# A change to a kernel

A Trainium2 kernel in raw Bass. Each change is traced through the code before it is run; then its result is given, and at the end why.

## The inputs

From the reference program:

~~~python
kernel_name = 'mk_conv_seq_d1_conv_nhwc256_r4_7c1208'
~~~

The reference program's inputs, by name, type and shape:

~~~text
x: float32 [32, 56, 56, 64]
L0_conv_norm1_w: float32 [64]
L0_conv_norm1_b: float32 [64]
L0_conv_qkv_w: float32 [192, 64]
L0_conv_proj_w: float32 [64, 64]
L0_conv_proj_b: float32 [64]
L0_conv_cpb_w1: float32 [128, 2]
L0_conv_cpb_b1: float32 [128]
L0_conv_cpb_w2: float32 [8, 128]
L0_conv_h_times: float32 []
L0_conv_pow_para: float32 []
L0_conv_ws_scalar: float32 []
L0_conv_ws_scalar2: float32 []
L0_conv_norm2_w: float32 [64]
L0_conv_norm2_b: float32 [64]
L0_conv_fc1_w: float32 [256, 64]
L0_conv_fc1_b: float32 [256]
L0_conv_fc2_w: float32 [64, 256]
L0_conv_fc2_b: float32 [64]
~~~

## The kernel

This version passes the check below.

~~~python
from contextlib import ExitStack
import numpy as np
import concourse.bass as bass
from concourse import mybir
F32 = mybir.dt.float32
F16 = mybir.dt.float16
ACT = mybir.ActivationFunctionType
ALU = mybir.AluOpType
AX_X = mybir.AxisListType.X
WIN = 7
N = WIN * WIN
SHIFT = 3
HEADS = 8
D = 8
C = HEADS * D
HID = 4 * C
PAIRS = 4
W0 = 64
R = W0 + N
RM = R + 8
T = PAIRS * 2 * N
UP = 2 * PAIRS
UT = 2 * T
HT = UT // 2
HK = HEADS * N
SPAN = 2 * WIN - 1
KEYS = N - 1
BIAS = 2 * KEYS
HALF = KEYS // 2
VC = 2 * D + 2
EPS = 1e-5
U = 8
NVEC = 23 + SPAN
NWT = 768
RING = 4
LAG = 4
FIRST = 7
def swin_block(nc, x, c_vec, c_weights, c_projb, c_keys, c_diag, c_shift, out):
    NSB = x.shape[0]
    ctx = ExitStack()
    with ctx:
        def sb(name, shape, dt=F32):
            return ctx.enter_context(nc.sbuf_tensor(name, shape, dt))
        def ps(name, shape):
            return ctx.enter_context(nc.psum_tensor(name, shape, F32))
        def sem(name):
            return ctx.enter_context(nc.semaphore(name))
        vec = sb("vec", [128, NVEC])
        weights = sb("weights", [128, NWT])
        diag = sb("diag", [RM, 2 * 4, N], F16)
        shiftw = sb("shiftw", [RM, 4, 3, N], F16)
        projb = sb("projb", [R, C])
        n1w, n1b, n2w, n2b, fc2b, lopart, cpbb1 = (vec[:, n:n + 1] for n in range(7))
        b1 = vec[:, 7:9]
        cpbw1 = vec[:, 9:11]
        cpbw2 = vec[:, 11:11 + HEADS]
        scal = vec[:, 19:23]
        line = vec[:, 23:23 + SPAN]
        ident = weights[:, 0:128]
        wqk = weights[:, 128:256]
        wproj = weights[:, 256:320]
        w1 = weights[:, 320:576]
        wv = weights[:, 576:640].rearrange("c (e f) -> c e f", e=2)
        w2 = weights[:, 640:768].rearrange("k (a c) -> k a c", a=2)
        st = sb("st", [128, 12, 4])
        tab = sb("tab", [128, 8, SPAN])
        sides = sb("sides", [128, 2, SPAN])
        hidden = sb("hidden", [128, SPAN, SPAN])
        first = sb("first", [W0 + HEADS, N])
        heads = sb("heads", [W0 + HEADS, HALF, N])
        mhalf = sb("mhalf", [R, UP])
        bias_t = sb("bias_t", [BIAS, HEADS, N])
        bias_hi = sb("bias_hi", [BIAS, HEADS, N], F16)
        bias_rows = sb("bias_rows", [BIAS, HEADS, N], F16)
        xin = [sb(f"xin{r}", [R, UP, C]) for r in range(RING)]
        xres = [sb(f"xres{r}", [R, UP, C]) for r in range(RING)]
        sum1 = sb("sum1", [R, UP])
        y0 = sb("y0", [R, UP, C])
        sq1 = sb("sq1", [R, UP, C])
        ss1 = sb("ss1", [R, UP])
        veps1 = sb("veps1", [R, UP])
        rstd1 = sb("rstd1", [R, UP])
        y1 = sb("y1", [R, UP, C])
        yT = sb("yT", [2 * C, UT // 2])
        hl = sb("hl", [128, 2, 2, 2, T // 2], F16)
        qp = [[sb(f"qp{n}{b}", [128, HEADS, T], F16) for b in range(2)] for n in range(2)]
        kp = [[sb(f"kp{n}{b}", [128, HEADS, T], F16) for b in range(2)] for n in range(2)]
        vx = [sb(f"vx{r}", [R, 16, 4, VC]) for r in range(RING)]
        nm = [sb(f"nm{n}", [RM, 2 * 4], F16) for n in range(LAG)]
        nmd = [sb(f"nmd{n}", [RM, 2 * 4, N], F16) for n in range(LAG)]
        pT = [sb(f"pT{n}", [R, 2, 4, N]) for n in range(LAG)]
        rec = sb("rec", [R, 4 * PAIRS, 2])
        on = sb("on", [R, UP, C])
        oT = sb("oT", [2 * C, 4, R])
        sum2 = sb("sum2", [R, UP])
        z0 = sb("z0", [R, UP, C])
        sq2 = sb("sq2", [R, UP, C])
        ss2 = sb("ss2", [R, UP])
        veps2 = sb("veps2", [R, UP])
        rstd2 = sb("rstd2", [R, UP])
        z1 = sb("z1", [R, UP, C])
        zT = sb("zT", [2 * C, UT // 2])
        gl = sb("gl", [128, 2, 2, UT // 2])
        mT = sb("mT", [2 * C, UP, W0])
        res = [sb(f"res{r}", [R, UP * C]) for r in range(2)]
        parts = nc.dram_tensor("parts", [RING, 2, 2, 2, D, HEADS, T], F16, kind="Internal").ap()
        spread = nc.dram_tensor("spread", [HEADS, KEYS, N], F32, kind="Internal").ap()
        S = ps("S", [128, 512])
        ST = ps("ST", [128, 2, 512])
        O = ps("O", [128, 512])
        M = ps("M", [128, 4, 512])
        c_vec_in = sem("c_vec_in")
        c_weights_in = sem("c_weights_in")
        c_const_in = sem("c_const_in")
        c_keys_in = [[sem(f"c_keys_in{n}{b}") for b in range(2)] for n in range(2)]
        c_zero = sem("c_zero")
        c_blank = sem("c_blank")
        c_values = sem("c_values")
        c_chain = sem("c_chain")
        c_scaled = sem("c_scaled")
        c_act = sem("c_act")
        c_pool = sem("c_pool")
        c_tb = sem("c_tb")
        c_heads = sem("c_heads")
        c_spread = sem("c_spread")
        c_rows_in = sem("c_rows_in")
        c_bias = sem("c_bias")
        c_q = [[sem(f"c_q{n}{b}") for b in range(2)] for n in range(2)]
        s_x = [sem(f"s_x{r}") for r in range(RING)]
        s_sum1 = sem("s_sum1")
        s_y0 = sem("s_y0")
        s_sq1 = sem("s_sq1")
        s_ss1 = sem("s_ss1")
        s_ve1 = sem("s_ve1")
        s_rs1 = sem("s_rs1")
        s_y1 = sem("s_y1")
        s_xres = sem("s_xres")
        s_yTp = sem("s_yTp")
        s_yT = sem("s_yT")
        s_qk = sem("s_qk")
        s_hi = sem("s_hi")
        s_lo = sem("s_lo")
        s_parts = [sem(f"s_parts{b}") for b in range(2)]
        s_q = [[sem(f"s_q{n}{b}") for b in range(2)] for n in range(2)]
        s_vp = sem("s_vp")
        s_vx = sem("s_vx")
        s_sc = sem("s_sc")
        s_nm = sem("s_nm")
        s_nmd = sem("s_nmd")
        s_sh = sem("s_sh")
        s_e = sem("s_e")
        s_pv = sem("s_pv")
        s_rec = sem("s_rec")
        s_on = sem("s_on")
        s_oTp = sem("s_oTp")
        s_oT = sem("s_oT")
        s_pj = sem("s_pj")
        s_att = sem("s_att")
        s_sum2 = sem("s_sum2")
        s_z0 = sem("s_z0")
        s_sq2 = sem("s_sq2")
        s_ss2 = sem("s_ss2")
        s_ve2 = sem("s_ve2")
        s_rs2 = sem("s_rs2")
        s_z1 = sem("s_z1")
        s_zTp = sem("s_zTp")
        s_zT = sem("s_zT")
        s_f = sem("s_f")
        s_g = sem("s_g")
        s_m = sem("s_m")
        s_mT = sem("s_mT")
        s_mo = sem("s_mo")
        s_res = sem("s_res")
        s_out = [sem(f"s_out{r}") for r in range(2)]
        ZEROED = RING + 2
        BLANK = 3
        VALUES = 3 * RING
        C_EXP, C_BASE, C_HID = 2, 10, 19
        def on_chip(u):
            return not isinstance(u, int) or 0 <= u < NSB
        def later(u, k=1):
            return not isinstance(u, int) or u >= k
        def rounds(eng, body):
            for i in range(-3, FIRST):
                body(i, i % 4)
            last = FIRST + 4 * ((NSB - 3 - FIRST) // 4)
            with eng.Fori(FIRST, last - 3, 4) as i:
                for t in range(4):
                    body(i + t, (FIRST + t) % 4)
            for i in range(last, NSB + 4):
                body(i, i % 4)
        def at_unit(i, k, back):
            return i + (k - back) // U, (k - back) % U
        def loaded(u, r):
            return 8 * u + 32 - 8 * (r % RING)
        block = ctx.enter_context(nc.Block())
        @block.sync
        def _(sp):
            sp.dma_start(vec[:], c_vec).then_inc(c_vec_in, 16)
            def held(value):
                return value if isinstance(value, int) else sp.snap(value)
            def load(u, r):
                src, used = [x[u, w] for w in range(2)], held(u - RING + 1)
                if later(u, RING):
                    sp.wait_ge(s_xres, used)
                else:
                    sp.wait_ge(c_zero, u + 1)
                for w in range(2):
                    sp.dma_start(xin[r % RING][W0 * w:W0 * w + N], src[w]).then_inc(s_x[r % RING], 16)
            def store(u, r):
                dst, made = [out[u, w] for w in range(2)], held(u + 1)
                sp.wait_ge(s_res, made)
                for w in range(2):
                    sp.dma_start(dst[w], res[r % 2][W0 * w:W0 * w + N].rearrange("n (a c) -> n a c", c=C)
                                 ).then_inc(s_out[r % 2], 16)
            def write_parts(u, r):
                sp.wait_ge(s_lo, u + 1)
                for b in range(2):
                    for qk in range(2):
                        sp.dma_start(parts[r % RING, b, qk].rearrange("s d h t -> (d h) s t"),
                                     hl[C * qk:C * qk + C, :, b].rearrange("m s a t -> m s (a t)")).then_inc(s_parts[b], 16)
            def load_weights():
                sp.dma_start(weights[:], c_weights).then_inc(c_weights_in, 16)
            def load_constants():
                for dst, src in ((diag, c_diag), (shiftw, c_shift), (projb, c_projb)):
                    sp.dma_start(dst[:], src).then_inc(c_const_in, 16)
            def load_keys(n):
                for b in range(2):
                    sp.dma_start(kp[n][b][0:BIAS], c_keys).then_inc(c_keys_in[n][b], 16)
            def spread_bias():
                sp.wait_ge(c_heads, 3)
                for half in range(2):
                    sp.dma_start(spread[:, HALF * half:HALF * half + HALF], heads[W0 * half:W0 * half + HEADS]
                                 ).then_inc(c_spread, 16)
                sp.wait_ge(c_spread, 32)
                for half in range(2):
                    sp.dma_start(bias_t[KEYS * half:KEYS * half + KEYS], spread.rearrange("h k q -> k h q")
                                 ).then_inc(c_rows_in, 16)
            def read_parts(u, r, b):
                if b == 0 and later(u, 2):
                    sp.wait_ge(s_sh, U * u - U)
                sp.wait_ge(s_parts[b], 32 * u + 32)
                q, k, landed = qp[r % 2][b], kp[r % 2][b], s_q[r % 2][b]
                both = [parts[r % RING, b, qk].rearrange("s d h t -> (s d) h t") for qk in range(2)]
                sp.dma_start(q[BIAS:BIAS + 2 * D], both[0]).then_inc(landed, 16)
                sp.dma_start(k[BIAS:BIAS + 2 * D], both[1]).then_inc(landed, 16)
                sp.dma_start(q[BIAS + 2 * D:BIAS + 4 * D], both[0]).then_inc(landed, 16)
                sp.dma_start(k[BIAS + 2 * D:BIAS + 3 * D], parts[r % RING, b, 1, 1]).then_inc(landed, 16)
                sp.dma_start(k[BIAS + 3 * D:BIAS + 4 * D], parts[r % RING, b, 1, 0]).then_inc(landed, 16)
            def body(i, m):
                a, n, g = i + 1, i + 3, i - 4
                if on_chip(n):
                    load(n, m + 3)
                if isinstance(i, int) and i == -3:
                    load_weights()
                if isinstance(i, int) and i == -2:
                    load_constants()
                    load_keys(0)
                    spread_bias()
                if on_chip(g):
                    store(g, m)
                if on_chip(a):
                    write_parts(a, m + 1)
                    read_parts(a, m + 1, 0)
                    read_parts(a, m + 1, 1)
                if isinstance(i, int) and i == -1:
                    load_keys(1)
            rounds(sp, body)
            for r in range(2):
                sp.wait_ge(s_out[r], 16 * NSB)
        @block.gpsimd
        def _(pool):
            for r in range(RING):
                nc.gpsimd.memset(xin[r][:], 0.0).then_inc(c_zero, 1)
            nc.gpsimd.memset(mhalf[:], -0.5).then_inc(c_zero, 1)
            nc.gpsimd.memset(mT[:], 0.0).then_inc(c_zero, 1)
            def power_of_distance():
                pool.wait_ge(c_chain, C_BASE)
                nc.gpsimd.tensor_tensor(tab[:, 3, :], tab[:, 2, :], tab[:, 7, :], ALU.pow).then_inc(c_pool, 1)
            def blank_values(r):
                nc.gpsimd.memset(vx[r][:], 0.0).then_inc(c_values, 1)
                pool.wait_ge(c_values, 3 * r + 1)
                nc.gpsimd.memset(vx[r][0:N, :, :, 2 * D:2 * D + 1], 1.0).then_inc(c_values, 1)
                nc.gpsimd.memset(vx[r][W0:W0 + N, :, :, 2 * D + 1:2 * D + 2], 1.0).then_inc(c_values, 1)
                pool.wait_ge(c_values, 3 * r + 3)
            pool.wait_ge(c_zero, ZEROED)
            blank_values(0)
            blank_values(1)
            power_of_distance()
            def shift_rows(u, j):
                g = U * u + j
                pool.wait_ge(s_nm, g + 1)
                if later(u) or j >= LAG:
                    pool.wait_ge(s_sh, g + 1 - LAG)
                nc.gpsimd.tensor_tensor(nmd[j % LAG][:], diag[:], nm[j % LAG][:].unsqueeze(2).broadcast_to([RM, 2 * 4, N]),
                                        ALU.mult).then_inc(s_nmd, 1)
            def ln1_rstd(u):
                pool.wait_ge(s_ve1, u + 1)
                if later(u):
                    pool.wait_ge(s_y1, u)
                nc.gpsimd.tensor_tensor(rstd1[:], veps1[:], mhalf[:], ALU.pow).then_inc(s_rs1, 1)
            def ln1_rows(u):
                pool.wait_ge(s_rs1, u + 1)
                if later(u):
                    pool.wait_ge(s_yTp, u)
                nc.gpsimd.tensor_tensor(y1[:], y0[:], rstd1[:].unsqueeze(2).broadcast_to([R, UP, C]),
                                        ALU.mult).then_inc(s_y1, 1)
            def keep_residual(u, r):
                pool.wait_ge(s_x[r % RING], loaded(u, r))
                if later(u, RING):
                    pool.wait_ge(s_res, u - RING + 1)
                nc.gpsimd.tensor_tensor(xres[r % RING][:], xin[r % RING][:], projb[:].unsqueeze(1).broadcast_to([R, UP, C]),
                                        ALU.add).then_inc(s_xres, 1)
            def ln2_rstd(u):
                pool.wait_ge(s_ve2, u + 1)
                if later(u):
                    pool.wait_ge(s_z1, u)
                nc.gpsimd.tensor_tensor(rstd2[:], veps2[:], mhalf[:], ALU.pow).then_inc(s_rs2, 1)
            def ln2_rows(u):
                pool.wait_ge(s_rs2, u + 1)
                if later(u):
                    pool.wait_ge(s_zTp, u)
                nc.gpsimd.tensor_tensor(z1[:], z0[:], rstd2[:].unsqueeze(2).broadcast_to([R, UP, C]),
                                        ALU.mult).then_inc(s_z1, 1)
            def body(i, m):
                f, n, d = i + 2, i + 3, i - 2
                if isinstance(i, int) and i == 0:
                    blank_values(2)
                    blank_values(3)
                    pool.wait_ge(c_const_in, 48)
                for k in range(U):
                    if k == 0 and on_chip(i):
                        keep_residual(i, m)
                    if on_chip(i):
                        shift_rows(i, k)
                    if k == 1 and on_chip(f):
                        ln1_rows(f)
                    if k == 4 and on_chip(d):
                        ln2_rstd(d)
                        ln2_rows(d)
                    if k == 7 and on_chip(n):
                        ln1_rstd(n)
            rounds(pool, body)
        @block.scalar
        def _(act):
            act.wait_ge(c_vec_in, 16)
            act.wait_ge(c_chain, C_EXP)
            nc.scalar.activation(st[:, 1, :], st[:, 0, :], ACT.Exp, scale=-1.0).then_inc(c_act, 1)
            act.wait_ge(c_act, 1)
            nc.scalar.activation(st[:, 2, 0:3], st[:, 1, 0:3], ACT.Ln, bias=1.0).then_inc(c_act, 1)
            def place_bias(n, b):
                act.wait_ge(c_bias, 1)
                nc.scalar.activation(qp[n][b][0:BIAS].rearrange("p h (w q) -> p h w q", q=N),
                                     bias_rows[:].unsqueeze(2).broadcast_to([BIAS, HEADS, 8, N]), ACT.Copy).then_inc(c_q[n][b], 1)
            def square1(u):
                act.wait_ge(s_y0, u + 1)
                if later(u):
                    act.wait_ge(s_ss1, u)
                nc.scalar.activation(sq1[:], y0[:], ACT.Square).then_inc(s_sq1, 1)
            def high_parts(u):
                act.wait_ge(s_qk, u + 1)
                if later(u):
                    for b in range(2):
                        act.wait_ge(s_parts[b], 32 * u)
                nc.scalar.activation(hl[:, 0].rearrange("m b a t -> m a b t"),
                                     M[:, 0:2, 0:HT].rearrange("m a (b t) -> m a b t", b=2), ACT.Copy).then_inc(s_hi, 1)
            def place_v(u, r):
                act.wait_ge(s_vp, u + 1)
                if not later(u, RING):
                    act.wait_ge(c_values, 3 * u + 3)
                dst = vx[r % RING][:].rearrange("n s h f -> n (s h) f")
                for e in range(2):
                    rows = slice(W0 * e, W0 * e + N)
                    nc.scalar.activation(dst[rows, :, D * e:D * e + D].rearrange("n (a s) d -> n a s d", a=2),
                                         M[rows, 2:4, 0:256].rearrange("n a (s d) -> n a s d", d=D),
                                         ACT.Copy).then_inc(s_vx, 1)
            def exp(u, j):
                g = U * u + j
                act.wait_ge(s_sh, g + 1)
                if later(u) or j >= LAG:
                    act.wait_ge(s_pv, g + 1 - LAG)
                nc.scalar.activation(pT[j % LAG][:].rearrange("k w h q -> k (w h q)"), ST[0:R, j % 2, 0:HK],
                                     ACT.Exp).then_inc(s_e, 1)
            def evac_oT(u):
                act.wait_ge(s_oTp, u + 1)
                if later(u):
                    act.wait_ge(s_pj, u)
                nc.scalar.activation(oT[:], M[:, 3, :].rearrange("c (p r) -> c p r", p=4)[:, :, 0:R], ACT.Copy).then_inc(s_oT, 1)
            def square2(u):
                act.wait_ge(s_z0, u + 1)
                if later(u):
                    act.wait_ge(s_ss2, u)
                nc.scalar.activation(sq2[:], z0[:], ACT.Square).then_inc(s_sq2, 1)
            def gelu(u, c):
                act.wait_ge(s_f, 2 * u + 1 + c)
                if c == 0 and later(u):
                    act.wait_ge(s_m, u)
                nc.scalar.activation(gl[:, c], M[:, 2 * c:2 * c + 2, 0:HT], ACT.Gelu,
                                     bias=b1[:, c:c + 1]).then_inc(s_g, 1)
            def evac_m(u):
                act.wait_ge(s_m, u + 1)
                if later(u):
                    act.wait_ge(s_mo, u)
                nc.scalar.activation(mT[:, :, 0:N], M[:, 2, 0:HT].rearrange("c (w n) -> c w n", n=N),
                                     ACT.Identity, bias=fc2b[:, 0:1]).then_inc(s_mT, 1)
            def body(i, m):
                a, n, c, d, e = i + 1, i + 3, i - 1, i - 2, i - 3
                if isinstance(i, int) and i == 0:
                    place_bias(0, 1)
                    act.wait_ge(c_zero, ZEROED)
                for k in range(U):
                    if isinstance(i, int) and i == 0 and k in (5, 7):
                        place_bias(1, k // 7)
                    if k == 0 and on_chip(a):
                        high_parts(a)
                    if k == 1 and on_chip(a):
                        place_v(a, m + 1)
                    u, j = at_unit(i, k, 2)
                    if on_chip(u):
                        exp(u, j)
                    if k == 0 and on_chip(d):
                        square2(d)
                    if k == 2 and on_chip(e):
                        gelu(e, 0)
                        gelu(e, 1)
                    if k == 3 and on_chip(n):
                        square1(n)
                    if k == 4 and on_chip(c):
                        evac_oT(c)
                    if k == 5 and on_chip(e):
                        evac_m(e)
            rounds(act, body)
        @block.vector
        def _(dve):
            steps = [0]
            def then(ins):
                steps[0] += 1
                ins.then_inc(c_chain, 1)
                dve.wait_ge(c_chain, steps[0])
            V = nc.vector
            V.memset(S[:], -1.0).then_inc(c_blank, 1)
            V.memset(ST[:], 0.0).then_inc(c_blank, 1)
            V.memset(O[:], 1.0).then_inc(c_blank, 1)
            dve.wait_ge(c_vec_in, 16)
            then(V.scalar_tensor_tensor(st[:, 0, 0:3], scal[:, 0:3], -1.0, scal[:, 0:3], ALU.mult, ALU.max))
            then(V.tensor_scalar(st[:, 0, 3:4], scal[:, 3:4], 1.0, None, ALU.mult))
            then(V.tensor_scalar(st[:, 3, 0:3], scal[:, 0:3], 0.0, None, ALU.max))
            dve.wait_ge(c_act, 1)
            then(V.tensor_scalar(st[:, 4, 0:1], st[:, 1, 3:4], 1.0, None, ALU.add))
            then(V.reciprocal(st[:, 5, 0:1], st[:, 4, 0:1]))
            then(V.tensor_scalar(tab[:, 7, :], line, 0.0, st[:, 5, 0:1], ALU.mult, ALU.add))
            dve.wait_ge(c_act, 2)
            then(V.tensor_tensor(st[:, 6, 0:3], st[:, 3, 0:3], st[:, 2, 0:3], ALU.add))
            then(V.tensor_scalar(tab[:, 0, :], line, st[:, 6, 0:1], None, ALU.mult))
            then(V.scalar_tensor_tensor(tab[:, 1, :], tab[:, 0, :], -1.0, tab[:, 0, :], ALU.mult, ALU.max))
            then(V.tensor_scalar(tab[:, 2, :], tab[:, 1, :], st[:, 6, 1:2], 1e-6, ALU.mult, ALU.add))
            then(V.reciprocal(st[:, 7, 0:1], st[:, 6, 2:3]))
            then(V.tensor_scalar(tab[:, 4, :], tab[:, 0, :], 0.0, None, ALU.is_lt))
            then(V.tensor_scalar(tab[:, 5, :], tab[:, 0, :], 0.0, None, ALU.is_gt))
            then(V.tensor_tensor(tab[:, 6, :], tab[:, 5, :], tab[:, 4, :], ALU.subtract))
            dve.wait_ge(c_pool, 1)
            then(V.scalar_tensor_tensor(tab[:, 1, :], tab[:, 3, :], st[:, 7, 0:1], tab[:, 6, :], ALU.mult, ALU.mult))
            then(V.tensor_scalar(sides[:, 0, :], tab[:, 1, :], cpbw1[:, 0:1], None, ALU.mult))
            then(V.tensor_scalar(sides[:, 1, :], tab[:, 1, :], cpbw1[:, 1:2], cpbb1, ALU.mult, ALU.add))
            then(V.tensor_tensor(hidden[:], sides[:, 0, :].unsqueeze(2).broadcast_to([128, SPAN, SPAN]),
                                 sides[:, 1, :].unsqueeze(1).broadcast_to([128, SPAN, SPAN]), ALU.add))
            then(V.tensor_scalar(hidden[:], hidden[:], 0.0, None, ALU.max))
            dve.wait_ge(c_weights_in, 16)
            V.tensor_scalar(wqk[:, 0:C], wqk[:, 0:C], float(D) ** -0.5, None, ALU.mult).then_inc(c_scaled, 1)
            def gather_heads():
                dve.wait_ge(c_tb, 1)
                then(V.tensor_copy(first[:], S[0:W0 + HEADS, 0:N]))
                for src, lo, hi in ((S[0:W0 + HEADS, N:10 * N], 0, 9), (ST[0:W0 + HEADS, 0, 0:10 * N], 9, 19),
                                    (ST[0:W0 + HEADS, 1, 0:5 * N], 19, 24)):
                    part = V.tensor_tensor(heads[:, lo:hi, :], src.rearrange("h (k q) -> h k q", q=N),
                                           first[:].unsqueeze(1).broadcast_to([W0 + HEADS, hi - lo, N]), ALU.subtract)
                    part.then_inc(c_heads, 1)
            def place_bias(n, b):
                dve.wait_ge(c_rows_in, 32)
                then(V.tensor_copy(bias_hi[:], bias_t[:]))
                V.scalar_tensor_tensor(bias_rows[:], bias_hi[:], lopart[0:BIAS], bias_t[:], ALU.mult, ALU.add).then_inc(c_bias, 1)
                dve.wait_ge(c_bias, 1)
                V.tensor_copy(qp[n][b][0:BIAS].rearrange("p h (w q) -> p h w q", q=N),
                              bias_rows[:].unsqueeze(2).broadcast_to([BIAS, HEADS, 8, N])).then_inc(c_q[n][b], 1)
            def ln1_sum(u, r):
                dve.wait_ge(s_x[r % RING], loaded(u, r))
                V.tensor_reduce(sum1[:], xin[r % RING][:], AX_X, ALU.add).then_inc(s_sum1, 1)
            def ln1_center(u, r):
                dve.wait_ge(s_sum1, u + 1)
                if later(u):
                    dve.wait_ge(s_y1, u)
                    dve.wait_ge(s_sq1, u)
                V.scalar_tensor_tensor(y0[:], sum1[:].unsqueeze(2).broadcast_to([R, UP, C]), -1.0 / C, xin[r % RING][:],
                                       ALU.mult, ALU.add).then_inc(s_y0, 1)
            def ln1_var(u):
                dve.wait_ge(s_sq1, u + 1)
                V.tensor_reduce(ss1[:], sq1[:], AX_X, ALU.add).then_inc(s_ss1, 1)
                dve.wait_ge(s_ss1, u + 1)
                if later(u):
                    dve.wait_ge(s_rs1, u)
                V.tensor_scalar(veps1[:], ss1[:], 1.0 / C, EPS, ALU.mult, ALU.add).then_inc(s_ve1, 1)
            def evac_yT(u):
                dve.wait_ge(s_yTp, u + 1)
                if later(u):
                    dve.wait_ge(s_vp, u)
                V.tensor_scalar(yT[:].rearrange("c (p w n) -> c p w n", p=4, w=2),
                                M[:, 1, :].rearrange("c (p w n) -> c p w n", w=2, n=W0)[:, :, :, 0:N], n1w[:, 0:1], n1b[:, 0:1], ALU.mult, ALU.add).then_inc(s_yT, 1)
            def low_parts(u):
                dve.wait_ge(s_hi, u + 1)
                V.tensor_tensor(hl[:, 1].rearrange("m b a t -> m a b t"),
                                M[:, 0:2, 0:HT].rearrange("m a (b t) -> m a b t", b=2),
                                hl[:, 0].rearrange("m b a t -> m a b t"), ALU.subtract).then_inc(s_lo, 1)
            def neg_max(u, j):
                g = U * u + j
                dve.wait_ge(s_sc, g + 1)
                if later(u) or j >= LAG:
                    dve.wait_ge(s_nmd, g + 1 - LAG)
                V.tensor_reduce(nm[j % LAG][:], S[0:RM, 0:HK].rearrange("q (h n) -> q h n", n=N),
                                AX_X, ALU.max, negate=True).then_inc(s_nm, 1)
            def normalise(u, b):
                dve.wait_ge(s_pv, U * u + 4 * b + 4)
                o = O[0:R, 0:PAIRS * 4 * VC].rearrange("r (a f) -> r a f", f=VC)
                V.reciprocal(rec[:], o[:, :, 2 * D:VC]).then_inc(s_rec, 1)
                dve.wait_ge(s_rec, 2 * u + b + 1)
                if b == 0 and later(u):
                    dve.wait_ge(s_oTp, u)
                V.tensor_tensor(on[:, PAIRS * b:PAIRS * b + PAIRS, :].rearrange("r p (h e d) -> r (p h) e d", e=2, d=D),
                                o[:, :, 0:2 * D].rearrange("r a (e d) -> r a e d", d=D),
                                rec[:].unsqueeze(3).broadcast_to([R, 4 * PAIRS, 2, D]), ALU.mult).then_inc(s_on, 1)
            def add_attention(u, r):
                dve.wait_ge(s_pj, u + 1)
                dve.wait_ge(s_xres, u + 1)
                held = xres[r % RING][:].rearrange("r (p h) c -> r p h c", h=2)
                V.tensor_tensor(held, M[0:R, 0:2, 0:4 * C].rearrange("r h (p c) -> r p h c", c=C), held,
                                ALU.add).then_inc(s_att, 1)
            def ln2_sum(u, r):
                dve.wait_ge(s_att, u + 1)
                V.tensor_reduce(sum2[:], xres[r % RING][:], AX_X, ALU.add).then_inc(s_sum2, 1)
            def ln2_center(u, r):
                dve.wait_ge(s_sum2, u + 1)
                if later(u):
                    dve.wait_ge(s_z1, u)
                    dve.wait_ge(s_sq2, u)
                V.scalar_tensor_tensor(z0[:], sum2[:].unsqueeze(2).broadcast_to([R, UP, C]), -1.0 / C, xres[r % RING][:],
                                       ALU.mult, ALU.add).then_inc(s_z0, 1)
            def ln2_var(u):
                dve.wait_ge(s_sq2, u + 1)
                V.tensor_reduce(ss2[:], sq2[:], AX_X, ALU.add).then_inc(s_ss2, 1)
                dve.wait_ge(s_ss2, u + 1)
                if later(u):
                    dve.wait_ge(s_rs2, u)
                V.tensor_scalar(veps2[:], ss2[:], 1.0 / C, EPS, ALU.mult, ALU.add).then_inc(s_ve2, 1)
            def evac_zT(u):
                dve.wait_ge(s_zTp, u + 1)
                if later(u):
                    dve.wait_ge(s_f, 2 * u)
                V.tensor_scalar(zT[:].rearrange("c (p w n) -> c p w n", p=4, w=2),
                                M[:, 2, :].rearrange("c (p w n) -> c p w n", w=2, n=W0)[:, :, :, 0:N], n2w[:, 0:1], n2b[:, 0:1], ALU.mult, ALU.add).then_inc(s_zT, 1)
            def result(u, r):
                dve.wait_ge(s_mo, u + 1)
                if later(u, 2):
                    dve.wait_ge(s_out[r % 2], 16 * u - 16 * (r % 2))
                V.tensor_tensor(res[r % 2][:], M[0:R, 3, :], xres[r % RING][:].rearrange("r p c -> r (p c)"),
                                ALU.add).then_inc(s_res, 1)
            def body(i, m):
                a, f, n, c, d, e, g = i + 1, i + 2, i + 3, i - 1, i - 2, i - 3, i - 4
                if isinstance(i, int) and i == -2:
                    gather_heads()
                if isinstance(i, int) and i == 0:
                    place_bias(0, 0)
                for k in range(U):
                    if k == 0:
                        if on_chip(d):
                            ln2_sum(d, m + 2)
                        if on_chip(e):
                            evac_zT(e)
                        if on_chip(c):
                            normalise(c, 0)
                    if k == 4 and on_chip(c):
                        normalise(c, 1)
                    if on_chip(i):
                        neg_max(i, k)
                    if k == 0:
                        if on_chip(g):
                            result(g, m)
                        if on_chip(d):
                            ln2_center(d, m + 2)
                    if k == 1:
                        if on_chip(a):
                            low_parts(a)
                        if on_chip(d):
                            ln2_var(d)
                    if k == 2 and on_chip(n):
                        ln1_sum(n, m + 3)
                    if k == 3 and on_chip(n):
                        ln1_center(n, m + 3)
                    if k == 4 and on_chip(f):
                        evac_yT(f)
                    if k == 5 and on_chip(n):
                        ln1_var(n)
                    if k == 6 and on_chip(c):
                        add_attention(c, m + 3)
            rounds(dve, body)
        @block.tensor
        def _(pe):
            MM = nc.tensor.matmul
            pe.wait_ge(c_vec_in, 16)
            pe.wait_ge(c_blank, BLANK)
            pe.wait_ge(c_chain, C_HID)
            for n in range(HALF + 1):
                for half in range(2):
                    kr, kc = divmod(HALF * half + n if n else 0, WIN)
                    dst = S[:] if n < 10 else ST[:, n // 10 - 1, :]
                    mm = MM(dst[W0 * half:W0 * half + HEADS, N * (n % 10):N * (n % 10) + N], cpbw2,
                            hidden[:, kr:kr + WIN, kc:kc + WIN], start=True, stop=True, tile_position=(0, W0 * half))
            mm.then_inc(c_tb, 1)
            def span(j):
                return T // 2 * (j % 2) + 2 * N * ((j % 4) // 2)
            def variant(r, j):
                return 2 * (r % 4 == 3 and j >= 4) + (j % 4 == 3)
            def scores(u, r, j):
                b = j // 4
                if later(u) or j >= 1:
                    pe.wait_ge(s_nm, U * u + j)
                if j % 4 == 0:
                    pe.wait_ge(s_q[r % 2][b], 80 * (u // 2) + 80)
                    if not later(u, 2):
                        pe.wait_ge(c_q[u % 2][b], 1)
                        pe.wait_ge(c_keys_in[u % 2][b], 16)
                q, key, v = qp[r % 2][b], kp[r % 2][b], variant(r, j)
                for w in range(2):
                    t = slice(span(j) + N * w, span(j) + N * w + N)
                    for hp in range(4):
                        for e in range(2):
                            mm = MM(S[W0 * e:W0 * e + N, N * (4 * w + hp):N * (4 * w + hp + 1)], q[:, 2 * hp + e, t],
                                    key[:, 2 * hp + e, t], start=(w == 0 and hp == 0), stop=(v == 0), skip_group_check=True)
                first = 0 if v >= 2 else 4
                for e in range(2 if v else 0):
                    mm = MM(S[W0 * e:W0 * e + N, N * first:HK], shiftw[:, v, 2, :],
                            diag[:, first:8, :].rearrange("r h n -> r (h n)"), start=False, stop=True, skip_group_check=True)
                mm.then_inc(s_sc, 1)
            def scores_T(u, r, j):
                q, key = qp[r % 2][j // 4], kp[r % 2][j // 4]
                if later(u) or j >= 2:
                    pe.wait_ge(s_e, U * u + j - 1)
                for w in range(2):
                    t = slice(span(j) + N * w, span(j) + N * w + N)
                    for hp in range(4):
                        for e in range(2):
                            MM(ST[W0 * e:W0 * e + N, j % 2, N * (4 * w + hp):N * (4 * w + hp + 1)], key[:, 2 * hp + e, t],
                               q[:, 2 * hp + e, t], start=(w == 0 and hp == 0), stop=False, skip_group_check=True)
            def shift(u, r, j):
                pe.wait_ge(s_nmd, U * u + j + 1)
                for e in range(2):
                    mm = MM(ST[W0 * e:W0 * e + N, j % 2, 0:HK], shiftw[:, variant(r, j), e, :],
                            nmd[j % LAG][:].rearrange("r h n -> r (h n)"), start=False, stop=True, skip_group_check=True)
                mm.then_inc(s_sh, 1)
            def times_v(u, r, j):
                p = j % 4
                pe.wait_ge(s_e, U * u + j + 1)
                if j == 0:
                    pe.wait_ge(s_vx, 2 * u + 2)
                if p == 0 and (later(u) or j == 4):
                    pe.wait_ge(s_on, 2 * u + j // 4)
                window = 8 * (j % 2) + 4 * (j // 4) + 2 * ((j % 4) // 2)
                for hp in range(4):
                    for w in range(2):
                        mm = MM(O[W0 * w:W0 * w + N, (4 * p + hp) * VC:(4 * p + hp + 1) * VC],
                                pT[j % LAG][:, w, hp, :], vx[r % RING][:, window + w, hp, :],
                                start=True, stop=True, tile_position=(0, W0 * w))
                mm.then_inc(s_pv, 1)
            def turn_tokens(bank, src, sem_out):
                tokens = src[:].rearrange("r p c -> r (p c)")
                for q in range(4):
                    mm = nc.tensor.transpose(M[:, bank, 2 * W0 * q:2 * W0 * q + R], tokens[:, 2 * C * q:2 * C * q + 2 * C],
                                             ident[0:R, 0:R])
                mm.then_inc(sem_out, 1)
            def turn_y(u, e):
                pe.wait_ge(s_y1, u + 1)
                if on_chip(e):
                    pe.wait_ge(s_g, 2 * e + 1)
                elif later(u):
                    pe.wait_ge(s_lo, u)
                turn_tokens(1, y1, s_yTp)
            def project_qk(u, d):
                pe.wait_ge(s_yT, u + 1)
                if on_chip(d):
                    pe.wait_ge(s_att, d + 1)
                for h in range(2):
                    rows = slice(C * h, C * h + C)
                    mm = MM(M[:, h, 0:HT], wqk[rows, :], yT[rows, :], start=True, stop=True)
                mm.then_inc(s_qk, 1)
            def room_for_v(u, e, g):
                if on_chip(e):
                    pe.wait_ge(s_zT, e + 1)
                elif later(u):
                    pe.wait_ge(s_vx, 2 * u)
                if on_chip(g):
                    pe.wait_ge(s_res, g + 1)
            def project_v(u):
                for s in range(8):
                    for h in range(2):
                        for e in range(2):
                            rows = slice(C * h, C * h + C)
                            mm = MM(M[W0 * e:W0 * e + N, 2 + h, 32 * s:32 * s + 32], yT[rows, N * s:N * s + N],
                                    wv[rows, e, :], start=True, stop=True, tile_position=(C * h, W0 * e))
                mm.then_inc(s_vp, 1)
            def turn_o(u, e, a):
                pe.wait_ge(s_on, 2 * u + 2)
                if not on_chip(e):
                    pe.wait_ge(s_vx, 2 * a + 2)
                turn_tokens(3, on, s_oTp)
            def project_out(u, f):
                pe.wait_ge(s_oT, u + 1)
                if on_chip(f):
                    pe.wait_ge(s_yT, f + 1)
                for q in range(4):
                    for h in range(2):
                        rows = slice(C * h, C * h + C)
                        mm = MM(M[0:R, h, C * q:C * q + C], oT[rows, q, :], wproj[rows, :], start=True, stop=True)
                mm.then_inc(s_pj, 1)
            def turn_z(u, e, a):
                pe.wait_ge(s_z1, u + 1)
                if on_chip(e):
                    pe.wait_ge(s_mT, e + 1)
                else:
                    pe.wait_ge(s_vx, 2 * a + 2)
                turn_tokens(2, z1, s_zTp)
            def fc1(u, c):
                for h in range(2):
                    rows = slice(C * h, C * h + C)
                    mm = MM(M[:, 2 * c + h, 0:HT], w1[rows, 128 * c:128 * c + 128], zT[rows, :], start=True, stop=True)
                mm.then_inc(s_f, 1)
            def fc1_low(u, a, d):
                pe.wait_ge(s_zT, u + 1)
                if on_chip(a):
                    pe.wait_ge(s_lo, a + 1)
                elif on_chip(d):
                    pe.wait_ge(s_att, d + 1)
                fc1(u, 0)
            def fc1_high(u, a, g):
                if on_chip(a):
                    pe.wait_ge(s_vx, 2 * a + 2)
                elif on_chip(g):
                    pe.wait_ge(s_res, g + 1)
                fc1(u, 1)
            def fc2(u):
                pe.wait_ge(s_g, 2 * u + 2)
                for c in range(2):
                    for h in range(2):
                        mm = MM(M[C * h:C * h + C, 2, 0:HT], w2[:, c, :], gl[:, c, h, :],
                                start=(c == 0), stop=(c == 1), tile_position=(0, C * h), skip_group_check=True)
                mm.then_inc(s_m, 1)
            def turn_back(u):
                pe.wait_ge(s_mT, u + 1)
                src = mT[:].rearrange("c w n -> c (w n)")
                for q in range(4):
                    mm = nc.tensor.transpose(M[0:R, 3, 2 * C * q:2 * C * q + 2 * C], src[:, 2 * W0 * q:2 * W0 * q + R],
                                             ident[:])
                mm.then_inc(s_mo, 1)
            def body(i, m):
                a, f, c, d, e, g = i + 1, i + 2, i - 1, i - 2, i - 3, i - 4
                if i == -2:
                    pe.wait_ge(c_weights_in, 16)
                    pe.wait_ge(c_scaled, 1)
                if i == 0:
                    pe.wait_ge(c_const_in, 48)
                for k in range(U):
                    u2, j2 = at_unit(i, k, 2)
                    r2 = m if k >= 2 else m + 3
                    u4, j4 = at_unit(i, k, 4)
                    r4 = m if k >= 4 else m + 3
                    if k == 0 and on_chip(g):
                        turn_back(g)
                    if on_chip(i):
                        scores(i, m, k)
                    if k == 1 and on_chip(a):
                        room_for_v(a, e, g)
                    if on_chip(u2):
                        scores_T(u2, r2, j2)
                    if k == 0 and on_chip(a):
                        project_qk(a, d)
                    if k == 1 and on_chip(a):
                        project_v(a)
                    if k == 2 and on_chip(e):
                        fc1_low(e, a, d)
                    if k == 3 and on_chip(e):
                        fc1_high(e, a, g)
                    if k == 4 and on_chip(f):
                        turn_y(f, e)
                    if k == 5 and on_chip(c):
                        turn_o(c, e, a)
                    if k == 6 and on_chip(c):
                        project_out(c, f)
                    if k == 7 and on_chip(d):
                        turn_z(d, e, a)
                    if on_chip(u2):
                        shift(u2, r2, j2)
                    if on_chip(u4):
                        times_v(u4, r4, j4)
                    if k == 4 and on_chip(e):
                        fc2(e)
            for i in range(-3, NSB + 4):
                body(i, i % 4)
def shape_constants():
    ident = np.eye(128, dtype=np.float32)
    co = np.stack(np.meshgrid(np.arange(WIN), np.arange(WIN), indexing="ij")).reshape(2, -1)
    keys = np.zeros((BIAS, HEADS, 8, N), np.float16)
    lopart = np.zeros((128, 1), np.float32)
    lopart[KEYS:BIAS] = -1.0
    for row in range(BIAS):
        keys[row, :, :, N - 2 - row % KEYS] = 1.0
    part = np.where(np.arange(WIN) < WIN - SHIFT, 0, 1)
    prow, pcol = part[co[0]], part[co[1]]
    diag = np.zeros((RM, 2, 4, N), np.float16)
    shiftw = np.zeros((RM, 4, 3, N), np.float16)
    for e in range(2):
        diag[W0 * e:W0 * e + N] = np.eye(N)[:, None, None, :]
        shiftw[W0 * e:W0 * e + N, :, e] = 1.0
    for w in range(2):
        for r in range(2):
            for c in range(2):
                row = 4 * w + 2 * r + c
                for first, factor in ((N, 24992.0), (R, 8.0)):
                    diag[first + row] = 0.0
                    diag[first + row, w] = np.where((prow == r) & (pcol == c), -40000.0, 0.0)
                    for v in range(4):
                        unseen = ((prow != r) & bool(v // 2)) | ((pcol != c) & bool(v % 2 and w == 1))
                        shiftw[first + row, v, :] = np.where(unseen, factor, 0.0)
    line = (np.arange(-(WIN - 1), WIN, dtype=np.float32) / np.float32(WIN - 1)).astype(np.float32)
    return ident, keys.reshape(BIAS, HEADS, 8 * N), lopart, diag.reshape(RM, 8, N), shiftw, line
def kernel(x, L0_conv_norm1_w, L0_conv_norm1_b, L0_conv_qkv_w, L0_conv_proj_w, L0_conv_proj_b, L0_conv_cpb_w1,
           L0_conv_cpb_b1, L0_conv_cpb_w2, L0_conv_h_times, L0_conv_pow_para, L0_conv_ws_scalar, L0_conv_ws_scalar2,
           L0_conv_norm2_w, L0_conv_norm2_b, L0_conv_fc1_w, L0_conv_fc1_b, L0_conv_fc2_w, L0_conv_fc2_b):
    import concourse.bacc as bacc
    from concourse.bass_utils import run_bass_kernel_spmd
    B, H, W, _ = x.shape
    nh, nw = H // WIN, W // WIN
    def rows(a):
        return np.broadcast_to(np.asarray(a).reshape(1, -1), (R, np.asarray(a).size))
    xs = np.roll(np.asarray(x), (-SHIFT, -SHIFT), axis=(1, 2))
    xs = xs.reshape(B, nh, WIN, PAIRS, 2, WIN, C).transpose(0, 1, 4, 2, 5, 3, 6).reshape(B * nh // 2, 2, 2, N, PAIRS, C)
    xs = xs.transpose(0, 2, 3, 1, 4, 5).reshape(B * nh // 2, 2, N, UP, C)
    ident, keys, lopart, diag, shiftw, line = shape_constants()
    def twice(a):
        a = np.asarray(a)
        return np.tile(a.reshape(C, a.size // C), (2, 1))
    def every(*a):
        return np.broadcast_to(np.concatenate([np.asarray(v).reshape(-1) for v in a]), (128, sum(np.asarray(v).size for v in a)))
    qkv = np.asarray(L0_conv_qkv_w).reshape(3, HEADS, D, C)
    fc2_wT = np.asarray(L0_conv_fc2_w).T.reshape(2, 128, C).transpose(1, 0, 2)
    vectors = [twice(L0_conv_norm1_w), twice(L0_conv_norm1_b), twice(L0_conv_norm2_w), twice(L0_conv_norm2_b),
               twice(L0_conv_fc2_b), lopart, np.asarray(L0_conv_cpb_b1).reshape(128, 1),
               np.asarray(L0_conv_fc1_b).reshape(2, 128).T, np.asarray(L0_conv_cpb_w1), np.asarray(L0_conv_cpb_w2).T,
               every(L0_conv_h_times, L0_conv_ws_scalar, L0_conv_ws_scalar2, L0_conv_pow_para), every(line)]
    matrices = [ident, twice(qkv[0:2].transpose(3, 0, 2, 1)), twice(np.asarray(L0_conv_proj_w).T),
                twice(np.asarray(L0_conv_fc1_w).T), twice(qkv[2].reshape(4, 2, D, C).transpose(3, 1, 0, 2)),
                fc2_wT.reshape(128, 2 * C)]
    ins = {
        "x": xs, "c_vec": np.concatenate(vectors, axis=1), "c_weights": np.concatenate(matrices, axis=1),
        "c_projb": rows(L0_conv_proj_b), "c_keys": keys, "c_diag": diag, "c_shift": shiftw,
    }
    nc = bacc.Bacc("TRN2", target_bir_lowering=False, num_devices=1)
    arrays, aps = {}, {}
    for name, a in ins.items():
        a = np.ascontiguousarray(a)
        arrays["in_" + name] = a
        aps[name] = nc.dram_tensor("in_" + name, a.shape, mybir.dt.from_np(a.dtype), kind="ExternalInput").ap()
    out = nc.dram_tensor("out", xs.shape, F32, kind="ExternalOutput").ap()
    swin_block(nc, out=out, **aps)
    r = run_bass_kernel_spmd(nc, [arrays], core_ids=[0])
    got = r.results[0]["out"]
    got = got.reshape(B * nh // 2, 2, N, 2, PAIRS, C).transpose(0, 3, 1, 2, 4, 5)
    got = got.reshape(B, nh, 2, WIN, WIN, PAIRS, C).transpose(0, 1, 3, 5, 2, 4, 6).reshape(B, H, W, C)
    return np.roll(got, (SHIFT, SHIFT), axis=(1, 2))
~~~

## The check

Each version is built for the chip and then run in the instruction-level simulator with its race detector on. The run must end, and the outputs must be finite and agree with the reference within bounds. A version can fail by a data race, a semaphore race, a deadlock, NaN or inf, wrong values, a read of memory that it has not written, or a refusal by the build. The simulator fills memory that was never written with NaN and refuses most reads of bytes that still belong to an earlier tile.

## Change 1, to the kernel above

~~~diff
--- before.py
+++ after.py
@@ -31,7 +31,7 @@
 EPS = 1e-5
 U = 8
 NVEC = 23 + SPAN
-NWT = 768
+NWT = 896
 RING = 4
 LAG = 4
 FIRST = 7
@@ -58,10 +58,10 @@
         line = vec[:, 23:23 + SPAN]
         ident = weights[:, 0:128]
         wqk = weights[:, 128:256]
-        wproj = weights[:, 256:320]
-        w1 = weights[:, 320:576]
-        wv = weights[:, 576:640].rearrange("c (e f) -> c e f", e=2)
-        w2 = weights[:, 640:768].rearrange("k (a c) -> k a c", a=2)
+        wproj = weights[:, 256:384]
+        w1 = weights[:, 384:640]
+        wv = weights[:, 640:768].rearrange("c (e f) -> c e f", e=2)
+        w2 = weights[:, 768:896].rearrange("k (a c) -> k a c", a=2)
         st = sb("st", [128, 12, 4])
         tab = sb("tab", [128, 8, SPAN])
         sides = sb("sides", [128, 2, SPAN])
@@ -371,8 +371,8 @@
                 dst = vx[r % RING][:].rearrange("n s h f -> n (s h) f")
                 for e in range(2):
                     rows = slice(W0 * e, W0 * e + N)
-                    nc.scalar.activation(dst[rows, :, D * e:D * e + D].rearrange("n (a s) d -> n a s d", a=2),
-                                         M[rows, 2:4, 0:256].rearrange("n a (s d) -> n a s d", d=D),
+                    nc.scalar.activation(dst[rows, :, D * e:D * e + D],
+                                         M[rows, 2, :].rearrange("n (s d) -> n s d", d=D),
                                          ACT.Copy).then_inc(s_vx, 1)
             def exp(u, j):
                 g = U * u + j
@@ -531,7 +531,7 @@
                 dve.wait_ge(s_pj, u + 1)
                 dve.wait_ge(s_xres, u + 1)
                 held = xres[r % RING][:].rearrange("r (p h) c -> r p h c", h=2)
-                V.tensor_tensor(held, M[0:R, 0:2, 0:4 * C].rearrange("r h (p c) -> r p h c", c=C), held,
+                V.tensor_tensor(held, M[0:R, 0, :].rearrange("r (p h c) -> r p h c", h=2, c=C), held,
                                 ALU.add).then_inc(s_att, 1)
             def ln2_sum(u, r):
                 dve.wait_ge(s_att, u + 1)
@@ -662,11 +662,11 @@
                     pe.wait_ge(s_vx, 2 * u + 2)
                 if p == 0 and (later(u) or j == 4):
                     pe.wait_ge(s_on, 2 * u + j // 4)
-                window = 8 * (j % 2) + 4 * (j // 4) + 2 * ((j % 4) // 2)
+                window = 8 * (j // 4) + 4 * ((j % 4) // 2) + j % 2
                 for hp in range(4):
                     for w in range(2):
                         mm = MM(O[W0 * w:W0 * w + N, (4 * p + hp) * VC:(4 * p + hp + 1) * VC],
-                                pT[j % LAG][:, w, hp, :], vx[r % RING][:, window + w, hp, :],
+                                pT[j % LAG][:, w, hp, :], vx[r % RING][:, window + 2 * w, hp, :],
                                 start=True, stop=True, tile_position=(0, W0 * w))
                 mm.then_inc(s_pv, 1)
             def turn_tokens(bank, src, sem_out):
@@ -699,11 +699,9 @@
                     pe.wait_ge(s_res, g + 1)
             def project_v(u):
                 for s in range(8):
-                    for h in range(2):
-                        for e in range(2):
-                            rows = slice(C * h, C * h + C)
-                            mm = MM(M[W0 * e:W0 * e + N, 2 + h, 32 * s:32 * s + 32], yT[rows, N * s:N * s + N],
-                                    wv[rows, e, :], start=True, stop=True, tile_position=(C * h, W0 * e))
+                    for e in range(2):
+                        mm = MM(M[W0 * e:W0 * e + N, 2, C * s:C * s + C], yT[:, N * s:N * s + N], wv[:, e, :],
+                                start=True, stop=True, tile_position=(0, W0 * e))
                 mm.then_inc(s_vp, 1)
             def turn_o(u, e, a):
                 pe.wait_ge(s_on, 2 * u + 2)
@@ -715,9 +713,9 @@
                 if on_chip(f):
                     pe.wait_ge(s_yT, f + 1)
                 for q in range(4):
-                    for h in range(2):
-                        rows = slice(C * h, C * h + C)
-                        mm = MM(M[0:R, h, C * q:C * q + C], oT[rows, q, :], wproj[rows, :], start=True, stop=True)
+                    for w in range(2):
+                        mm = MM(M[W0 * w:W0 * w + N, 0, 2 * C * q:2 * C * q + 2 * C], oT[:, q, W0 * w:W0 * w + N], wproj,
+                                start=True, stop=True, tile_position=(0, W0 * w))
                 mm.then_inc(s_pj, 1)
             def turn_z(u, e, a):
                 pe.wait_ge(s_z1, u + 1)
@@ -845,6 +843,11 @@
     def twice(a):
         a = np.asarray(a)
         return np.tile(a.reshape(C, a.size // C), (2, 1))
+    def apart(a):
+        a = np.asarray(a).reshape(C, -1, a.shape[-1])
+        both = np.zeros((2, C, a.shape[1], 2, a.shape[2]), np.float32)
+        both[0, :, :, 0], both[1, :, :, 1] = a, a
+        return both.reshape(2 * C, -1)
     def every(*a):
         return np.broadcast_to(np.concatenate([np.asarray(v).reshape(-1) for v in a]), (128, sum(np.asarray(v).size for v in a)))
     qkv = np.asarray(L0_conv_qkv_w).reshape(3, HEADS, D, C)
@@ -853,8 +856,9 @@
                twice(L0_conv_fc2_b), lopart, np.asarray(L0_conv_cpb_b1).reshape(128, 1),
                np.asarray(L0_conv_fc1_b).reshape(2, 128).T, np.asarray(L0_conv_cpb_w1), np.asarray(L0_conv_cpb_w2).T,
                every(L0_conv_h_times, L0_conv_ws_scalar, L0_conv_ws_scalar2, L0_conv_pow_para), every(line)]
-    matrices = [ident, twice(qkv[0:2].transpose(3, 0, 2, 1)), twice(np.asarray(L0_conv_proj_w).T),
-                twice(np.asarray(L0_conv_fc1_w).T), twice(qkv[2].reshape(4, 2, D, C).transpose(3, 1, 0, 2)),
+    matrices = [ident, twice(qkv[0:2].transpose(3, 0, 2, 1)), apart(np.asarray(L0_conv_proj_w).T),
+                twice(np.asarray(L0_conv_fc1_w).T),
+                apart(qkv[2].reshape(4, 2, D, C).transpose(3, 1, 0, 2).reshape(C, 2, C // 2)),
                 fc2_wT.reshape(128, 2 * C)]
     ins = {
         "x": xs, "c_vec": np.concatenate(vectors, axis=1), "c_weights": np.concatenate(matrices, axis=1),
~~~

### Trace

1. Hunks in order.
 - `NWT` goes 768 to 896, so `weights` is [128, 896].
 - `wproj` becomes columns 256:384, `w1` 384:640, `wv` 640:768 as (e=2, f=64), `w2` 768:896.
 - `place_v` reads `M[rows, 2, :]` (one bank, 512 columns) instead of banks 2 and 3, and writes `vx`.
 - `add_attention` reads `M[0:R, 0, :]` (bank 0, 512 columns) instead of banks 0 and 1, columns 0:256.
 - `times_v` takes a new `window` and `window + 2 * w`.
 - `project_v` contracts all 128 rows of `yT`, with output in bank 2 only.
 - `project_out` contracts all 128 rows of `oT`, with output in bank 0 only, in two 49-row groups at partitions 0 and 64.
 - Host: `apart` builds block-diagonal weights for proj and v.

2. Does the host layout fill the new columns? The list is ident 128, qk 128, proj via `apart`, fc1 256, v via `apart`, fc2 128. For proj, `a` is (64, 1, 64), `both` is (2, 64, 1, 2, 64), and the result is (128, 128). For v, `a` is (64, 2, 32), `both` is (2, 64, 2, 2, 32), and the result is (128, 128) with column 64e + 32h + f. The sum is 128+128+128+256+128+128 = 896, equal to `NWT`. The slices agree with this order. Growth in SBUF is 512 bytes per partition.

3. `project_v`: `yT[:, N*s:N*s+N]` is [128, 49], s = 0..7, ending at column 392, the width of `yT`. The moving operand `wv[:, e, :]` is [128, 64]. Output is `M[64e:64e+49, 2, 64s:64s+64]`; s = 7 ends at 512, exactly one bank. Start partitions 0 and 64 agree with `tile_position=(0, W0 * e)`. Both e groups share one row tile and lie in different quadrants, so the two-row-tile clash in the Trainium skill's PSUM page does not arise. Each matmul has `start=True` over disjoint columns, and no sum is carried, so clearing the bits of the bank loses nothing.

4. Does the v index still match? The column is 64s + 32h + 8hp + d. `place_v` splits it into 64 groups of 8, group 8s + 4h + hp, so the `vx` window is 2s + h. In `times_v` the unit has h = j % 2 and s = 4(j//4) + 2((j%4)//2) + w. Then 2s + h = 8(j//4) + 4((j%4)//2) + 2w + j%2. For j = 0, w = 0 and 1 give 0 and 2. For j = 5, w = 1 gives 8+0+2+1 = 11, against s = 5, h = 1: 11. For j = 7, w = 1 gives 15. All agree. `place_v` reads only `rows` of 49, which `project_v` wrote.

5. Are the waits on banks 2 and 3 enough? `room_for_v` still waits `s_zT` and `s_res`; `fc1_high` and `turn_o` still wait on `s_vx`. Bank 3 has one user less, bank 2 the same users. `s_vx` still rises by 2 per unit. No wait was removed.

6. `project_out` in bank 0: it waits `s_oT`, and `s_yT` of f when f is on chip. Who last read bank 0? `low_parts(a)`, or `gelu(e, 0)`. At i = 1, k = 6, PE has passed `turn_o`, and fc1/gelu of e = -2 do not exist. In the steady state, `fc2(e)` at k = 4 waits `s_g >= 2e + 2`, so gelu has finished. For `low_parts(a)`, `fc1_low` waits `s_lo >= a + 1` when e is on chip. When e is not, `turn_y` waits `s_lo >= u` with u = f = a + 1, the same value. The next writer, `project_qk`, waits `s_att`. The order holds here.

7. Values of `project_out`: `oT[:, q, 64w:64w+49]` is [128, 49]; for w = 1 it ends at 113, the size of R. The output column is 128q + 64h + c, and `add_attention` splits it as (p h c), matching `held`. On rows 0..48 and 64..112 the numbers are right.

8. Which rows does `add_attention` read? `M[0:R, 0, :]` is rows 0..112, all 512 columns. The new matmuls name rows 0..48 and 64..112. Rows 49..63 are no longer written by `project_out`. The old form used `oT[rows, q, :]`, all 113 columns, and so wrote rows 49..63. Question: does another writer cover `M[49:64, 0, 0:512]` before the first read?

9. Writers of bank 0: `project_qk` with `M[:, h, 0:HT]`, HT = 392, h = 0; `fc1(u, 0)` with `M[:, 0, 0:HT]`; and `project_out`. The first two cover all 128 partitions, but only columns 0..391. The initial memsets name `S`, `ST` and `O`, not `M`; the head matmuls at setup write `S` and `ST`. Those are separate tensors: 1 + 2 + 1 + 4 = 8 banks, none shared. `turn_tokens` uses banks 1, 2 and 3, and `turn_back` bank 3. So `M[49:64, 0, 392:512]` has no writer in the program.

10. Does a 49-row matmul fill the rest of its quadrant? The Trainium skill's PSUM page says that inactive partitions of a written quadrant get their bit set, while the data stays untouched. The 15 rows by 120 columns stay as never written, filled with NaN.

11. First trip: `add_attention(0, ...)` at i = 1, k = 6 waits `s_pj >= 1`, then reads those bytes. Columns 392..511 fall in `held` slots p = 3, h = 0 (from c = 8) and h = 1. The NaN enters `xres[0][49:64, 6:8, :]`.

12. Would it stay in padding? `ln2_sum` and `ln2_center` run over all R rows, so `z1` rows 49..63 become NaN there. `turn_tokens(2, z1, ...)` contracts over rows 0..112 with `ident[0:R, 0:R]`; if a transpose is computed as `in.T @ identity`, NaN times 0 reaches the real tokens too. `store` picks only real rows, but that comes later than the read.

13. The remaining reads of R rows stay covered: `O` was memset to 1, and bank 3 in `result` is written by `turn_back` on `M[0:R, 3, ...]`, all 512 columns.

14. Forecast: layout, indices and ordering hold. The certain fault, on every schedule, is that `add_attention` reads `M[49:64, 0, 392:512]`, which nothing writes. It is met at unit 0 as a read of unwritten PSUM, and NaN is its consequence. G ranks first, with E as the other form in which the same fault may be reported.

Verdict before the run: it reads memory that it has not written, or goes out of bounds (chance of passing: 4 in 100).

### Result

The version read memory that it had not written, or went out of bounds.

~~~text
RuntimeError: Attempt to read data for psum tensor M (id: 4) accessed memory that's partially uninitialized
~~~

## Trying a fix

Step 9 names the bytes: the message's tensor M is read by `add_attention` at `M[0:R, 0, :]`, and `M[49:64, 0, 392:512]` has no writer. One initial write of bank 0 suffices, counted in `BLANK` so that PE waits for it and the change's matmuls stay.

~~~diff
--- before.py
+++ after.py
@@ -174,5 +174,5 @@
         s_out = [sem(f"s_out{r}") for r in range(2)]
         ZEROED = RING + 2
-        BLANK = 3
+        BLANK = 4
         VALUES = 3 * RING
         C_EXP, C_BASE, C_HID = 2, 10, 19
@@ -442,4 +442,5 @@
             V.memset(ST[:], 0.0).then_inc(c_blank, 1)
             V.memset(O[:], 1.0).then_inc(c_blank, 1)
+            V.memset(M[:, 0, :], 0.0).then_inc(c_blank, 1)
             dve.wait_ge(c_vec_in, 16)
             then(V.scalar_tensor_tensor(st[:, 0, 0:3], scal[:, 0:3], -1.0, scal[:, 0:3], ALU.mult, ALU.max))
~~~

Four increments meet `BLANK = 4`, so every matmul follows the memset, and `s_pj` orders the read behind it. Rows 49..63 then hold zeros or finite leftovers from `project_qk` or `fc1`, which stay in padding. No space is added. The leftovers' writers precede `project_out` on PE, and `project_qk` waits `s_att`. The remaining risk is a fault in the new layout that the early stop hid. Chance of passing: 88 in 100.

The patched version passed the check.

The pass confirms that zeroing bank 0 before PE's first matmul closes the uncovered read, and that no second fault stood behind it for the check; the patched version was not run on a chip. The patch cures the fault. `project_out` keeps its two 49-row groups and no overlap between units is given up. Banks 1 to 3 need no blanking, since every byte read there has a writer before the read.

## Why change 1 failed

The rule comes from the check: the simulator refuses a read of PSUM bytes that nothing wrote. Before, `add_attention` read only columns 0..255 of banks 0 and 1, and there both `project_qk`, over all 128 partitions, and the full-width product over `oT[rows, q, :]` had written the padding rows. The change widened the read to all 512 columns of bank 0, and its `project_out` no longer writes rows 49..63, so columns 392..511 of those rows have no writer.

On a chip (not run), the Trainium skill's PSUM page says untouched data persists from an earlier kernel. Finite leftovers would stay in rows that `store` drops; a NaN or inf could spread through `turn_z`, so harm depends on them.

The trace in hindsight. The forecast was right. Steps 8 and 9 decided it: they compare the rows that the new `project_out` names with the rows `add_attention` reads, then list the writers of bank 0. Step 10 rightly rests on the statement that inactive partitions of a written quadrant keep their data. Recounted and confirmed: 896 weight columns, 8 PSUM banks, and `held` slot 6 from c = 8 and all of slot 7. The slice at the end of step 11, `xres[0][49:64, 6:8, :]`, is therefore too wide by c = 0..7 of slot 6, and in the run the read was refused before anything entered `xres`. The patched version keeps the new layout and adds only the zeroing and its count, so its pass bears out, for the check, the `vx` index and the bank order of steps 2 to 7.

To carry over. When a matmul over a padded row range is split into groups that name only the real rows, or a PSUM read is widened, compare the rows and columns a later full-range PSUM read takes with every writer of that bank, since the padding rows of a written quadrant keep their old data.
